# Splitting the first probability-value matmul step of each attention group into two column halves and re-spacing the accumulation steps

A Trainium2 kernel in raw Bass, reviewed for correctness before it was run.

## The reference

~~~python
import numpy as np
import jax
import jax.numpy as jnp
def _softmax(x, axis=-1):
    return jax.nn.softmax(x, axis=axis)
def _gelu(x):
    return jax.nn.gelu(x, approximate=True)
def _silu(x):
    return jax.nn.silu(x)
def _sigmoid(x):
    return jax.nn.sigmoid(x)
def _layernorm(x, axis=-1, eps=1e-05):
    m = jnp.mean(x, axis=axis, keepdims=True)
    v = jnp.var(x, axis=axis, keepdims=True)
    return (x - m) / jnp.sqrt(v + eps)
def _scatter_add(tgt, idx, src, axis=0):
    return tgt.at[idx].add(src)
def _segment_sum(src, seg, n):
    return jax.ops.segment_sum(src, seg, n)
kernel_name = 'mk_seq_postln_d1_jaxref_r8_0a2040'
def setup_inputs(seed: int=0):
    np.random.seed(seed)
    _w = jnp.asarray
    def _L0_attn_setup():
        import jax, jax.numpy as jnp
        import numpy as np
        N_HEAD = 16
        PAGE_SIZE = 32
        ROPE_THETA = 10000.0
        def _rope_tables(T, D, dtype):
            inv = 1.0 / ROPE_THETA ** (np.arange(0, D, 2, dtype=np.float32) / D)
            ang = np.outer(np.arange(T, dtype=np.float32), inv)
            return (jnp.asarray(np.cos(ang), dtype), jnp.asarray(np.sin(ang), dtype))
        def _apply_rope(x, cos, sin):
            x1 = x[..., 0::2]
            x2 = x[..., 1::2]
            c = cos[None, :, None, :]
            s = sin[None, :, None, :]
            out = jnp.stack([x1 * c - x2 * s, x1 * s + x2 * c], axis=-1)
            return out.reshape(x.shape)
        key = jax.random.key(seed)
        ks = jax.random.split(key, 6)
        B, T, E = (2, 256, 128)
        L = E // 2
        sc = lambda fan: 1.0 / np.sqrt(fan)
        return {'x': jax.random.normal(ks[0], (B, T, E), jnp.float32), 'wq': jax.random.normal(ks[1], (E, E), jnp.float32) * sc(E), 'w_down': jax.random.normal(ks[2], (E, L), jnp.float32) * sc(E), 'wk_up': jax.random.normal(ks[3], (L, E), jnp.float32) * sc(L), 'wv_up': jax.random.normal(ks[4], (L, E), jnp.float32) * sc(L), 'wo': jax.random.normal(ks[5], (E, E), jnp.float32) * sc(E)}
    _L0_attn_in = _L0_attn_setup()
    def _L0_ffn_setup():
        import jax, jax.numpy as jnp
        import numpy as np
        D, H, O, E, TOPK = (128, 512, 128, 8, 2)
        B, S = (4, 128)
        key = jax.random.key(seed)
        ks = jax.random.split(key, 12)
        std = 0.02
        return {'hidden_states': jax.random.normal(ks[0], (B, S, D), dtype=jnp.float32), 'norm_weight': jnp.ones((D,), dtype=jnp.float32), 'router_w': jax.random.normal(ks[1], (E, D), dtype=jnp.float32) * std, 'sw1': jax.random.normal(ks[2], (D, H), dtype=jnp.float32) * (1.0 / np.sqrt(D)), 'sb1': jnp.zeros((H,), dtype=jnp.float32), 'sw2': jax.random.normal(ks[3], (H, O), dtype=jnp.float32) * (1.0 / np.sqrt(H)), 'sb2': jnp.zeros((O,), dtype=jnp.float32), 'ew1': jax.random.normal(ks[4], (E, D, H), dtype=jnp.float32) * (1.0 / np.sqrt(D)), 'eb1': jnp.zeros((E, H), dtype=jnp.float32), 'ew2': jax.random.normal(ks[5], (E, H, O), dtype=jnp.float32) * (1.0 / np.sqrt(H)), 'eb2': jnp.zeros((E, O), dtype=jnp.float32)}
    _L0_ffn_in = _L0_ffn_setup()
    _d = {'L0_attn_x': _L0_attn_in['x'], 'L0_attn_wq': _L0_attn_in['wq'], 'L0_attn_w_down': _L0_attn_in['w_down'], 'L0_attn_wk_up': _L0_attn_in['wk_up'], 'L0_attn_wv_up': _L0_attn_in['wv_up'], 'L0_attn_wo': _L0_attn_in['wo'], 'L0_ffn_norm_weight': _L0_ffn_in['norm_weight'], 'L0_ffn_router_w': _L0_ffn_in['router_w'], 'L0_ffn_sw1': _L0_ffn_in['sw1'], 'L0_ffn_sb1': _L0_ffn_in['sb1'], 'L0_ffn_sw2': _L0_ffn_in['sw2'], 'L0_ffn_sb2': _L0_ffn_in['sb2'], 'L0_ffn_ew1': _L0_ffn_in['ew1'], 'L0_ffn_eb1': _L0_ffn_in['eb1'], 'L0_ffn_ew2': _L0_ffn_in['ew2'], 'L0_ffn_eb2': _L0_ffn_in['eb2']}
    _x0 = _d['L0_attn_x']
    _d['L0_attn_x'] = jax.random.normal(jax.random.fold_in(jax.random.key(seed), 1), (8, 512, 128), dtype=_x0.dtype)
    del _x0
    return _d
def reference(L0_attn_x, L0_attn_wq, L0_attn_w_down, L0_attn_wk_up, L0_attn_wv_up, L0_attn_wo, L0_ffn_norm_weight, L0_ffn_router_w, L0_ffn_sw1, L0_ffn_sb1, L0_ffn_sw2, L0_ffn_sb2, L0_ffn_ew1, L0_ffn_eb1, L0_ffn_ew2, L0_ffn_eb2):
    def _L0_attn_ref(x, wq, w_down, wk_up, wv_up, wo):
        import jax, jax.numpy as jnp
        import numpy as np
        N_HEAD = 16
        PAGE_SIZE = 32
        ROPE_THETA = 10000.0
        def _rope_tables(T, D, dtype):
            inv = 1.0 / ROPE_THETA ** (np.arange(0, D, 2, dtype=np.float32) / D)
            ang = np.outer(np.arange(T, dtype=np.float32), inv)
            return (jnp.asarray(np.cos(ang), dtype), jnp.asarray(np.sin(ang), dtype))
        def _apply_rope(x, cos, sin):
            x1 = x[..., 0::2]
            x2 = x[..., 1::2]
            c = cos[None, :, None, :]
            s = sin[None, :, None, :]
            out = jnp.stack([x1 * c - x2 * s, x1 * s + x2 * c], axis=-1)
            return out.reshape(x.shape)
        B, T, E = x.shape
        H = N_HEAD
        D = E // H
        q = (x @ wq).reshape(B, T, H, D)
        lat = x @ w_down
        k = (lat @ wk_up).reshape(B, T, H, D)
        v = (lat @ wv_up).reshape(B, T, H, D)
        cos, sin = _rope_tables(T, D, x.dtype)
        q = _apply_rope(q, cos, sin)
        k = _apply_rope(k, cos, sin)
        scale = 1.0 / jnp.sqrt(jnp.asarray(D, x.dtype))
        scores = jnp.einsum('bqhd,bkhd->bhqk', q, k) * scale
        pages = jnp.arange(T) // PAGE_SIZE
        allowed = pages[None, :] <= pages[:, None]
        scores = jnp.where(allowed[None, None], scores, jnp.finfo(scores.dtype).min)
        attn = jax.nn.softmax(scores, axis=-1)
        out = jnp.einsum('bhqk,bkhd->bqhd', attn, v).reshape(B, T, E)
        return out @ wo
    def _L0_ffn_ref(hidden_states, norm_weight, router_w, sw1, sb1, sw2, sb2, ew1, eb1, ew2, eb2):
        import jax, jax.numpy as jnp
        import numpy as np
        D, H, O, E, TOPK = (128, 512, 128, 8, 2)
        B, S = (4, 128)
        b, s, d = hidden_states.shape
        var = jnp.mean(jnp.square(hidden_states), axis=-1, keepdims=True)
        normed = hidden_states * jax.lax.rsqrt(var + 1e-08) * norm_weight
        shared = jnp.maximum(normed @ sw1 + sb1, 0.0) @ sw2 + sb2
        flat = normed.reshape(-1, d)
        T = flat.shape[0]
        probs = jax.nn.sigmoid(flat @ router_w.T)
        scores, idx = jax.lax.top_k(probs, TOPK)
        w = scores / (jnp.sum(scores, axis=-1, keepdims=True) + 1e-06)
        comb = jnp.zeros((T, E), dtype=flat.dtype)
        comb = comb.at[jnp.arange(T)[:, None], idx].add(w)
        h = jnp.maximum(jnp.einsum('td,edh->teh', flat, ew1) + eb1[None, :, :], 0.0)
        eo = jnp.einsum('teh,eho->teo', h, ew2) + eb2[None, :, :]
        routed = jnp.einsum('teo,te->to', eo, comb)
        return shared + routed.reshape(b, s, -1)
    x = L0_attn_x
    x = _layernorm(x + _L0_attn_ref(x, L0_attn_wq, L0_attn_w_down, L0_attn_wk_up, L0_attn_wv_up, L0_attn_wo), axis=-1)
    x = _layernorm(x + _L0_ffn_ref(x, L0_ffn_norm_weight, L0_ffn_router_w, L0_ffn_sw1, L0_ffn_sb1, L0_ffn_sw2, L0_ffn_sb2, L0_ffn_ew1, L0_ffn_eb1, L0_ffn_ew2, L0_ffn_eb2), axis=-1)
    return x
_drawn_inputs = setup_inputs
def setup_inputs(seed=0):
    import zlib
    import numpy as np
    out = dict(_drawn_inputs(seed))
    spreads = {'L0_ffn_norm_weight': (1.0, 0.2),
     'L0_ffn_sb1': (0.0, 0.1),
     'L0_ffn_sb2': (0.0, 0.1),
     'L0_ffn_eb1': (0.0, 0.1),
     'L0_ffn_eb2': (0.0, 0.1)}
    factors = {}
    for name, (base, spread) in spreads.items():
        noise = np.random.default_rng([zlib.crc32(name.encode()), seed]).standard_normal(out[name].shape)
        drawn = base * np.exp(spread * noise) if base else spread * noise
        out[name] = jnp.asarray(drawn.astype(out[name].dtype))
    for name, factor in factors.items():
        out[name] = (out[name] * factor).astype(out[name].dtype)
    return out
~~~

## The kernel before

This version passed the check below.

Parts that the change does not touch are left out, as marked.

~~~python
from contextlib import ExitStack
import numpy as np
import concourse.bass as bass
from concourse import mybir
F32 = mybir.dt.float32
BF16 = mybir.dt.bfloat16
F32R = mybir.dt.float32r
U32 = mybir.dt.uint32
ACT = mybir.ActivationFunctionType
ALU = mybir.AluOpType
AXIS_X = mybir.AxisListType.X
P = 128
N_HEAD = 16
PAGE = 32
ROPE_THETA = 10000.0
TOPK = 2
LN_EPS = 1e-5
RMS_EPS = 1e-8
TOPK_EPS = 1e-6
HALF = 64
PARTS = 3
RUNS = [(0, 0, 3), (0, 1, 2), (0, 2, 1)]
MASK_BIG = -1.0e38
# ... lines 24 to 30 left out
def due(starts, step, offset=0):
    return [b for b, first in starts.items() if first + offset == step]
def build(nc, x, xT_in, wq2, w_downT, wkv_up, wo, norm_weight, router_wT, sw1, sw2, sb2, b1T_in,
          ew1, ew2, eb2, rope_cos, rope_sin, stack_rows, ident_in, ident_bf_in,
          before_in, prior_in, region_in, thresholds_in, upto_in, tile_index_in, token_in, place_in, out):
    B, T, E = x.shape
    L = w_downT.shape[0]
    D = E // N_HEAD
    NE, _, H = ew1.shape
    assert E == P and D == 8 and T == 512
    QT = T // P
    NT = B * QT
    HT = H // P
    NP = N_HEAD // 2
    GH = 4
    NG = N_HEAD // GH
    PPB = P // PAGE
    N_MASK = QT * (PPB - 1)
    ROWS_CONST = PARTS + N_MASK
    ROW_TERM = PARTS
    ROW_MASK = ROW_TERM + D * sum(n for _, _, n in RUNS)
    PIECES = 2 * len(RUNS)
    DEPTH = ROW_MASK + N_MASK
    assert DEPTH <= HALF
    SCALE = 1.0 / float(np.sqrt(D))
    VW = 32
    PAIR = 2 * D
    SLOTS = 10
    LAG = 34
    NSTACK = 3
    FT = 2 * P
    ROWS = NT * P + FT
    N_TILES = NT * P * TOPK // FT + NE - 1
    MAX_E_TILES = NT * P // FT
    N_FULL = -(-((B - 2) * T * TOPK - NE * (FT - 1)) // FT)
    NBUF = 4
    NPROB = 14
    N_SHARED = NT // 2
    ROW_W = E + 4
    GROUPS = B * NG
    PER_B = NG * SLOTS
    PER_H = PER_B // 2
    END = GROUPS * SLOTS + LAG
    PROJECT = {(b, s): PER_B * b + (-52, -39)[s] for b in range(B) for s in range(2)}
    PROJECT[1, 1] = PROJECT[1, 0] + 6
    LOADS = {(b, s): PROJECT[b, s] + 13 for b in range(B) for s in range(2)}
    MAXIMA = {(b, half): PER_B * b + PER_H * (half + 1) for b in range(B) for half in range(2)}
    VALUES = {b: PER_B * b + 14 for b in range(B)}
    BASE = {b: LAG + PER_B * (b + 1) for b in range(B)}
    NAMES = ("heads0", "heads1", "attnT", "wo", "stats0", "stats1", "aggr", "norm", "xn", "token", "xnT", "low",
             "router", "gate", "above", "equal", "earlier", "either", "order", "chosen", "share", "total", "rank",
             "scaled", "row", "rows", "scatter")
    OFFSETS = dict.fromkeys(range(B - 3), (10, 11, 15, 18, 20, 21, 22, 26, 34, 39, 41, 44, 48, 64, 68, 69, 70, 71, 72,
# ... lines 84 to 92 left out
    LATE = (B - 2, B - 1)
    FINISH = {(name, b): BASE[b] + at for b in range(B) for name, at in zip(NAMES, OFFSETS[b], strict=True)}
    SCATTER = {(b, n): FINISH["scatter", b] + (2 * n if b < B - 3 else 2 * n // 3 if b == B - 1 else n)
               for b in range(B) for n in range(TOPK * QT)}
    SPLIT = {e: END + e // 2 for e in range(NE)}
    SPLIT_SHARED = END - PER_B
    CUM_FULL = FINISH["row", B - 3]
    PLAN_FULL, PLAN = END, FINISH["rows", B - 1] + 1
# ... lines 101 to 103 left out
    N_EARLY = len(units)
# ... lines 105 to 108 left out
    N_UNITS = len(units)
    assert N_UNITS == N_SHARED + N_TILES
    SUMS = END + place_of["routed", N_TILES - 1] + 5
    FINAL = {}
# ... lines 113 to 115 left out
    BIAS = {b: END + N_EARLY + 2 + 2 * b for b in range(B)}
    FIRST, LAST = PROJECT[0, 0], FINAL[B - 1] + 2
    def unit_at(n):
        return units[n] if 0 <= n < N_UNITS else (None, None)
    def finishing(name, step):
        return [b for b in range(B) if FINISH[name, b] == step]
# ... lines 122 to 128 left out
    for step in range(FIRST, LAST):
        X, sx, M, s = scores_at(step)
        to_act = [("exp", X * SLOTS + sx + i) for i in range(2)] if 0 <= X < GROUPS and sx % 2 == 0 else []
        to_dve = [max_key(M * SLOTS + s)] if 0 <= M < GROUPS and s % 2 == 0 else []
        to_act += [("maxima", b, half) for b, half in due(MAXIMA, step, 6)]
        to_act += [("values", b) for b in due(VALUES, step)]
# ... lines 135 to 151 left out
    RING_A = len([key for key in ring_a if key not in tail])
    RING_D = len([key for key in ring_d if key not in tail])
# ... lines 154 to 170 left out
    with ctx:
        def sb(name, shape, dt=F32, side="left"):
            return ctx.enter_context(nc.sbuf_tensor(name, shape, dt, side=side))
        def sem(name):
            return ctx.enter_context(nc.semaphore(name))
        psum = ctx.enter_context(nc.psum_tensor("psum", [P, 8, 512], F32))
        A_BANKS, D_PAIRS, PV_BANK, TURN_BANK, TAIL_BANK = (0, 1, 2), (3, 5), 7, 6, 7
# ... lines 178 to 201 left out
        W = H + HT * E
        Q_WORDS = K_WORDS = NP * T // 2
        S_WORDS = Q_WORDS + K_WORDS
        recycled = sb("recycled", [P, max(2 * S_WORDS, (NE + 1) * W)])
        w_sb = recycled[:, 0:(NE + 1) * W].rearrange("p (f w) -> p f w", w=W)
        FIRST_FFNS = S_WORDS // W
# ... lines 208 to 230 left out
        def asb(name, shape, dt=F32):
            return att.enter_context(nc.sbuf_tensor(name, shape, dt))
# ... lines 233 to 241 left out
        V_BLOCK = GH * VW + PAIR
        v_aug = [asb(f"v_aug{i}", [P, QT * 2, 2 * V_BLOCK]) for i in range(2)]
        v_of = [v[:, :, :].rearrange("p q (b w) -> p q b w", w=V_BLOCK)[:, :, :, 0:GH * VW]
                .rearrange("p q b (i c) -> p q b i c", c=VW) for v in v_aug]
        probs = asb("probs", [P, NPROB, T])
        xT = [asb(f"xT{i}", [P, T]) for i in range(NSTACK)]
# ... lines 248 to 283 left out
        scr_qk = nc.dram_tensor("scr_qk", [B, 2, PARTS * P, T], BF16, kind="Internal").ap()
        xs_dram = nc.dram_tensor("xs_dram", [NE * ROWS + FT, ROW_W], F32, kind="Internal").ap()
        ys_dram = nc.dram_tensor("ys_dram", [TOPK * NT * P + NBUF * FT, E], F32, kind="Internal").ap()
        scr_m = nc.dram_tensor("scr_m", [B, 2, PARTS * N_HEAD // 2, T], BF16, kind="Internal").ap()
# ... lines 288 to 301 left out
        s_mld = [sem(f"max_in{i}") for i in range(NSTACK)]
        s_pv, s_outT = sem("pv"), sem("outT")
        s_norm, s_mom, s_xn = (sem(n) for n in ("norm", "mom", "xn"))
        s_route, s_rows, s_place = sem("route"), sem("rows"), sem("place")
# ... lines 306 to 319 left out
        N_LATE = 16 * 12
        N_ROWS = 16 * 6
        def pool_did(*key):
            return s_pool, pooled[key] + 1
        def bank_of(*key):
            if key in tail:
                return psum[:, TAIL_BANK, :]
            if key in ring_a:
                return psum[:, A_BANKS[ring_a[key] % len(A_BANKS)], :]
            return pair_of_banks(*key)[:, 0, :]
        def pair_of_banks(*key):
            first = D_PAIRS[ring_d[key] % len(D_PAIRS)]
            return psum[:, first:first + 2, :]
        def full(*key):
            return (s_a_full, ring_a[key] + 1) if key in ring_a else (s_d_full, ring_d[key] + 1)
# ... lines 335 to 368 left out
        pair_of = lambda m: slice(2 * m, 2 * m + 2)
        rows_of = lambda dram, first: dram[bass.ds(first, FT), :].rearrange("(p j) e -> p j e", p=P)
        def memory_of_attention(engine):
            engine.wait_ge(s_pv, 4 * GROUPS)
            engine.wait_ge(s_mneg, 5 * 2 * B)
            engine.wait_ge(*done("maxima", B - 1, 1))
# ... lines 375 to 381 left out
        def stack_piece(b, s, n, pairs=slice(0, NP)):
            n, hp = divmod(n, 2)
            first = RUNS[n][s]
            i, r = b % NSTACK, HALF * hp + ROW_TERM + D * sum(run[2] for run in RUNS[:n])
            src = scr_qk[b, s].rearrange("(r h j) t -> h r j t", h=2, j=NP)[hp]
            return ((q_stack, k_stack)[s][i][r:r + D * RUNS[n][2], pairs, :].rearrange("d j t -> d (j t)"),
                    src[D * first:D * (first + RUNS[n][2]), pairs, :].rearrange("d j t -> d (j t)"))
        def first_stack(dma, s):
            for half in range(2):
# ... lines 391 to 393 left out
        def sync_program():
# ... lines 395 to 397 left out
            def place_rows(i):
                bf = lambda s, first, n: (stack_rows[s, first:first + n, :].bitcast(BF16).unsqueeze(1)
                                          .broadcast_to([n, NP, T]))
                for hp in range(2):
# ... lines 402 to 447 left out
            for step in range(FIRST, LAST):
# ... lines 449 to 461 left out
                for n in range(PIECES):
                    for b, s in due(LOADS, step, n):
                        if (b, s) != (0, 1):
                            if n == 0:
                                if s == 0 and b > 0:
                                    zero_rows(b)
                                sp.wait_ge(s_store[s], 16 * (b + 1))
# ... lines 469 to 480 left out
                if step == MAXIMA[1, 0] + 1:
                    place_rows(2)
                for n in range(len(late)):
                    if step == MAXIMA[1, 0] + 8 + n:
                        dma(*late[n]).then_inc(s_late, 16)
                for b in range(B):
                    if step == PER_B * b + 31:
                        dma(x_tok[:, b * QT:(b + 1) * QT, :], x[b].rearrange("(q p) e -> p q e", p=P)
                            ).then_inc(s_x[b], 16)
                if step == LAG + PER_B * (B - 2):
                    sp.wait_ge(*full("exp", PER_B * (B - 2) - 1))
                    load_weights([0], s_w_shared)
                    load_weights(range(1, FIRST_FFNS), s_weights)
                    load_weights(range(2 * FIRST_FFNS, NE + 1), s_weights)
                if step == LAG + PER_B * (B - 1):
                    sp.wait_ge(*full("exp", PER_B * (B - 1) - 1))
                    load_weights(range(FIRST_FFNS, 2 * FIRST_FFNS), s_weights)
                if step == END:
                    memory_of_attention(sp)
                    for u in range(NBUF):
                        load_tile(u)
                    dma(b2_rows[:, 0, :], sb2.rearrange("(a n) -> a n", a=1).broadcast_to([P, E])).then_inc(s_b2, 16)
                    dma(b2_rows[:, 1:, :], eb2.unsqueeze(0).broadcast_to([P, NE, E])).then_inc(s_b2, 16)
                if step == PLAN:
                    sp.wait_ge(s_padtile, 1)
                    dma(rows_of(xs_dram, NE * ROWS), pad[:, :, :]).then_inc(s_pad, 16)
                    sp.wait_ge(s_regend, 1)
                    for e_ in range(NE):
                        first = nc.sync.value_load(region_end[0:1, e_:e_ + 1], min_val=0, max_val=NE * ROWS - FT)
                        dma(rows_of(xs_dram, first), pad[:, :, :]).then_inc(s_pad, 16)
                kind, u = unit_at(step - END)
                if kind == "routed" and u + NBUF < N_TILES:
                    load_tile(u + NBUF)
            for r in range(NBUF):
                sp.wait_ge(s_ys[r], 16 * 2 * len(range(r, N_TILES, NBUF)))
            sp.wait_ge(s_w2, N_TILES)
            sp.wait_ge(s_wlo, NE)
            for b in range(B):
                for k in range(TOPK):
                    first = k * NT * P + b * T
                    dma(y_pair[:, b, k, :, :],
                        ys_dram[first:first + T, :].rearrange("(q p) e -> p q e", p=P)).then_inc(s_yin[b], 16)
            out_v = out.rearrange("b (q p) e -> b p q e", p=P)
            for b in range(B):
                sp.wait_ge(s_final, QT * (b + 1))
                dma(out_v[b], x_tok[:, b * QT:(b + 1) * QT, :]).then_inc(s_out, 16)
            sp.wait_ge(s_out, 16 * B)
        def tensor_program():
            mm, turn = nc.tensor.matmul, nc.tensor.transpose
            def exp_scores(G, s, i):
                b, g = divmod(G, NG)
                key = ("exp", G * SLOTS + s)
                plan = exp_plan(g, s)
                if i < len(plan):
                    h, kt, at = plan[i]
                    j, hp = divmod(h, 2)
                    rows = slice(HALF * hp, HALF * hp + DEPTH)
                    pe.wait_ge(*bank_free(*key))
                    pe.wait_ge(s_mld[b % NSTACK], maxima_of(b, g // 2))
                    ins = mm(bank_of(*key)[:, at:at + T - kt * P], k_stack[b % NSTACK][rows, j, kt * P:(kt + 1) * P],
                             q_stack[b % NSTACK][rows, j, kt * P:T], start=True, stop=True,
                             tile_position=(HALF * hp, 0))
                    if i == len(plan) - 1:
                        ins.then_inc(s_a_full, 1)
            def max_scores(G, s, i):
                b, g = divmod(G, NG)
                key = max_key(G * SLOTS + s)
                bank = pair_of_banks(*key)[:, s % 2, :]
                plan = max_plan(g, s)
                if i < len(plan):
                    h, qt, at = plan[i]
                    j, hp = divmod(h, 2)
                    rows = slice(HALF * hp, HALF * hp + DEPTH)
                    width = (qt + 1) * P
                    pe.wait_ge(*bank_free(*key))
                    pe.wait_ge(s_rows_in[b % NSTACK], N_ROWS)
                    if b == 0 and g < NG // 2:
                        pe.wait_ge(s_half, 16 * 2 * (PIECES + 1))
                    else:
                        pe.wait_ge(s_stack[b % NSTACK], load_of(b))
                    ins = mm(bank[:, at:at + width], q_stack[b % NSTACK][rows, j, qt * P:(qt + 1) * P],
                             k_stack[b % NSTACK][rows, j, 0:width], start=True, stop=True,
                             tile_position=(HALF * hp, 0))
                    if i == len(plan) - 1 and s % 2:
                        ins.then_inc(s_d_full, 1)
            def pv(G, kt):
                b, g = divmod(G, NG)
                a, second = divmod(g, 2)
                pe.wait_ge(*done("exp", G * SLOTS + {0: GH, 1: 2 * GH, 3: 2 * GH, 2: SLOTS}[kt] - 1))
                if kt == 0:
                    pe.wait_ge(s_outT, G // 2)
                    pe.wait_ge(*done("values", b))
                at = {0: (0, 0), 1: (GH, 0), 3: (GH, 3 * P)}
                for i in range(GH):
                    width = T - kt * P
                    s, c = (2 * GH + 1 - i % 2, 2 * P * (i // 2)) if kt == 2 else (at[kt][0] + (i ^ 1), at[kt][1])
                    window = GH * VW * second + VW * i
                    ins = mm(psum[VW * i:VW * (i + 1), PV_BANK, kt * P:T],
                             v_aug[b % 2][:, 2 * kt + a, window:window + VW],
                             probs[:, probs_at(G, s), c:c + width], start=(kt == 0 and not second),
                             stop=(kt == 2 and second == 1), skip_group_check=True, tile_position=(0, VW * i))
                ins.then_inc(s_pv, 1)
            def hidden(n, w, xh, xl):
                for i in range(2):
                    bank = psum[:, (2 * n + i) % 4, :]
                    pe.wait_ge(s_g, 2 * (n - 2) + i + 1)
                    for c in range(2):
                        at = slice((2 * i + c) * P, (2 * i + c + 1) * P)
                        dst = bank[:, c * FT:(c + 1) * FT]
                        mm(dst, w[:, 0, at], xh, start=True, stop=False)
                        mm(dst, w[:, 0, at], xl, start=False, stop=False)
                        ins = mm(dst, w[:, 1, at], xh, start=False, stop=True)
                    ins.then_inc(s_hid, 1)
            def project_out(n, w2):
                bank = psum[:, 4 + n % 2, :]
                pe.wait_ge(s_g, 2 * n + 2)
                pe.wait_ge(s_y, n - 1)
                for j in range(2):
                    for t4 in range(HT):
                        ins = mm(bank[:, j * P:(j + 1) * P], g_f[n % 2][:, t4, j * P:(j + 1) * P], w2[:, t4, :],
                                 start=(t4 == 0), stop=(t4 == HT - 1))
                ins.then_inc(s_o, 1)
            for step in range(FIRST, LAST):
                X, sx, M, s = scores_at(step)
                for i in range(2):
                    if 0 <= M < GROUPS and s % 2 == 0:
                        max_scores(M, s, i)
                        max_scores(M, s + 1, i)
                for i in range(2):
                    if 0 <= X < GROUPS and sx % 2 == 0:
                        exp_scores(X, sx, i)
                        exp_scores(X, sx + 1, i)
                if sx == 9 and 0 <= X < GROUPS:
                    pv(X, 0)
                for kt, at in ((1, 2), (3, 3), (2, 6)):
                    if sx == (at if X < GROUPS else 0) and 1 <= X <= GROUPS:
                        pv(X - 1, kt)
                for b, half in due(MAXIMA, step, 6):
                    key = ("maxima", b, half)
                    bank_bf = bank_of(*key).bitcast(BF16)
                    pe.wait_ge(*bank_free(*key))
                    pe.wait_ge(s_ident, 32)
                    pe.wait_ge(s_mneg, 5 * (2 * b + half + 1))
                    for j in range(QT):
                        ins = turn(bank_bf[0:PARTS * N_HEAD // 2, j * P:(j + 1) * P], m_parts[:, j, :], ident_bf[:, :])
                    ins.then_inc(s_a_full, 1)
                for b in due(VALUES, step):
                    key = ("values", b)
                    pe.wait_ge(*bank_free(*key))
                    pe.wait_ge(s_xT[b % NSTACK], 16 * (b // NSTACK + 1))
                    pe.wait_ge(*done("fold", 0))
                    for j in range(QT):
                        ins = mm(bank_of(*key)[:, j * P:(j + 1) * P], xT[b % NSTACK][:, j * P:(j + 1) * P],
                                 wkv_sb[:, 2, :], start=True, stop=True)
                    ins.then_inc(s_a_full, 1)
                if step == FIRST:
                    pe.wait_ge(s_wkv_in, 32)
                    mm(bank_of("fold", 0)[:, 0:3 * E], wd_in[:, :], wkv_in[:, :, :].rearrange("l k e -> l (k e)"),
                       start=True, stop=True).then_inc(s_a_full, 1)
                for b, s_ in due(PROJECT, step):
                    if s_ == 0:
                        pe.wait_ge(s_wq, 16)
                    else:
                        pe.wait_ge(*done("fold", 0))
                    pe.wait_ge(s_xT[b % NSTACK], 16 * (b // NSTACK + 1))
                    pe.wait_ge(*bank_free("project", b, s_))
                    for n in range(2):
                        ins = mm(pair_of_banks("project", b, s_)[:, n, :], (wq_sb, wkv_sb)[s_][:, n, :],
                                 xT[b % NSTACK][:, :], start=True, stop=True)
                    ins.then_inc(s_d_full, 1)
                for c in range(2):
                    for b in finishing(f"heads{c}", step):
                        key = heads_key(b, c)
                        bank = bank_of(*key) if key in tail else pair_of_banks(*key)[:, c, :]
                        pe.wait_ge(*bank_free(*key))
                        pe.wait_ge(s_outT, 2 * (b + 1))
                        for j in range(2):
                            at = (2 * c + j) * P
                            for a in range(2):
                                ins = turn(bank[:, (2 * j + a) * P:(2 * j + a + 1) * P],
                                           outT[:, a, at:at + P], ident[:, :])
                        if c or key in tail:
                            ins.then_inc(s_d_full, 1)
                for b in finishing("attnT", step):
                    key = ("attnT", b)
                    pe.wait_ge(*bank_free(*key))
                    pe.wait_ge(*done(*heads_key(b, 1)))
                    for j in range(QT):
                        ins = turn(bank_of(*key)[:, j * P:(j + 1) * P], attn[:, j, :], ident[:, :])
                    ins.then_inc(s_a_full, 1)
                for b in finishing("wo", step):
                    key = ("wo", b)
                    pe.wait_ge(*bank_free(*key))
                    pe.wait_ge(*done("attnT", b))
                    pe.wait_ge(s_late, N_LATE)
                    for j in range(QT):
                        ins = mm(bank_of(*key)[:, j * P:(j + 1) * P], attnT[:, j * P:(j + 1) * P],
                                 wo_sb[:, :], start=True, stop=True)
                    ins.then_inc(s_d_full, 1)
                for b in finishing("xnT", step):
                    key = ("xnT", b)
                    pe.wait_ge(*bank_free(*key))
                    pe.wait_ge(*xn_did(b))
                    for j in range(QT):
                        ins = turn(bank_of(*key)[:, j * P:(j + 1) * P], xn[b % 2][:, j, 0:E], ident[:, :])
                    ins.then_inc(s_a_full, 1)
                for b in finishing("router", step):
                    key = ("router", b)
                    pe.wait_ge(*bank_free(*key))
                    pe.wait_ge(s_setup, 1)
                    pe.wait_ge(*done("xnT", b))
                    for j in range(QT):
                        ins = mm(bank_of(*key)[:, j * NE:(j + 1) * NE], xnT[:, j * P:(j + 1) * P],
                                 rwT[:, :], start=True, stop=True)
                    ins.then_inc(s_a_full, 1)
                for b in finishing("rank", step):
                    key = ("rank", b)
                    ahead, total = bank_of(*key)[:, 0:QT * NE], bank_of(*key)[:, P:P + NE]
                    pe.wait_ge(*bank_free(*key))
                    pe.wait_ge(s_route, 18 * b + 8)
                    for j in range(QT):
                        mm(total, ones[:, :], chosen[:, QT - 1 + j, :], start=(j == 0), stop=(j == QT - 1))
                    for j in range(QT):
                        ins = mm(ahead, (prior if j == 0 else ones)[:, :],
                                 chosen[:, QT - 1 - j:2 * QT - 1 - j, :].rearrange("p q n -> p (q n)"),
                                 start=(j == 0), stop=(j == QT - 1))
# ... lines 707 to 709 left out
                if kind == "routed":
                    bank = psum[:, TURN_BANK, 0:FT]
                    pe.wait_ge(s_d_done, RING_D)
                    pe.wait_ge(s_xs[u % NBUF], 16 * (u // NBUF + 1))
# ... lines 714 to 735 left out
        def scalar_program():
            activate = nc.scalar.activation
            def relu(n, bias):
                for t4 in range(HT):
                    k, c = divmod(t4, 2)
                    act.wait_ge(s_hid, 2 * n + k + 1)
                    act.wait_ge(s_o, n - 1)
                    ins = activate(g_f[n % 2][:, t4, :], psum[:, (2 * n + k) % 4, c * FT:(c + 1) * FT],
                                   ACT.Relu, bias=bias(t4))
                    if c == 1:
                        ins.then_inc(s_g, 1)
            nc.scalar.dma_start(wq_sb[:, :, :], wq2).then_inc(s_wq, 16)
            for step in range(FIRST, LAST):
                X, sx, M, s = scores_at(step)
                if 0 <= X < GROUPS and sx % 2 == 0:
                    for n in (X * SLOTS + sx, X * SLOTS + sx + 1):
                        if n >= NPROB:
                            act.wait_ge(s_pv, pv_of_slot(*divmod(n - NPROB, SLOTS)))
                        act.wait_ge(*full("exp", n))
                        activate(probs[:, n % NPROB, :], bank_of("exp", n), ACT.Exp, scale=SCALE
                                 ).then_inc(s_a_done, 1)
                if sx == (6 if X < GROUPS else 0) and 1 <= X <= GROUPS and X % 2 == 0:
                    b, a = divmod(X // 2 - 1, 2)
                    act.wait_ge(s_pv, 4 * X)
                    if b >= 1:
                        act.wait_ge(*full(*heads_key(b - 1, 1)))
                    activate(outT[:, a, :], psum[:, PV_BANK, :], ACT.Copy).then_inc(s_outT, 1)
                for b, half in due(MAXIMA, step, 6):
                    act.wait_ge(*full("maxima", b, half))
# ... lines 765 to 768 left out
                for b in due(VALUES, step):
                    act.wait_ge(*full("values", b))
                    act.wait_ge(*pool_did("setup", 3))
                    act.wait_ge(s_pv, 4 * NG * (b - 1))
                    activate(v_of[b % 2][:, :, :, :, 0:D],
                             bank_of("values", b).rearrange("p (q b i d) -> p q b i d", q=2 * QT, b=2, d=D),
# ... lines 775 to 827 left out
                if kind == "routed":
                    memory_of_attention(act)
                    act.wait_ge(s_turn, u + 1)
                    if u >= 2:
                        act.wait_ge(s_hid, 2 * (place_of["routed", u - 2] + 1))
                    activate(x_hi[u % 2][:, :], psum[:, TURN_BANK, 0:FT], ACT.Copy
                             ).then_inc(s_xhi, 1)
                kind, u = unit_at(n)
# ... lines 836 to 847 left out
        def vector_program():
            v = nc.vector
            def plan_full_tiles():
# ... lines 851 to 865 left out
                v.tensor_tensor(passed[:, 0:n, :], index, per_tile(cum), ALU.is_ge).then_inc(s_plan, 1)
                v.tensor_scalar(left[:, :], cum[:, :], float(n), None, ALU.min).then_inc(s_plan, 1)
                dve.wait_ge(s_plan, 6)
                v.tensor_tensor(passed_n[:, 0:n, :], passed[:, 0:n, :], per_tile(n_tiles), ALU.mult).then_inc(s_plan, 1)
# ... lines 870 to 876 left out
                v.tensor_tensor(t_before[:, 0:n], tile_index[:, 0:n, 0], t_before[:, 0:n], ALU.subtract
                                ).then_inc(s_plan, 1)
                v.tensor_scalar(t_row[:, 0:n], t_expert[:, 0:n], float(ROWS), None, ALU.mult).then_inc(s_plan, 1)
                v.tensor_copy(table[:, 0, 0:n], t_expert[:, 0:n]).then_inc(s_plan, 1)
                dve.wait_ge(s_plan, 13)
# ... lines 882 to 885 left out
            def plan_other_tiles():
# ... lines 887 to 915 left out
                v.scalar_tensor_tensor(out=t_before[:, others], in0=tile_index[:, 0:n, 0], scalar=gone[:, 0:1],
                                       in1=t_before[:, others], op0=ALU.add, op1=ALU.subtract).then_inc(s_plan, 1)
                v.tensor_scalar(t_row[:, others], t_expert[:, others], float(ROWS), None, ALU.mult).then_inc(s_plan, 1)
                v.tensor_scalar(table[:, 0, others], t_expert[:, others], float(NE - 1), None, ALU.min
                                ).then_inc(s_plan, 1)
                dve.wait_ge(s_plan, 29)
                v.scalar_tensor_tensor(out=t_row[:, others], in0=t_before[:, others], scalar=float(FT),
                                       in1=t_row[:, others], op0=ALU.mult, op1=ALU.add).then_inc(s_plan, 1)
                dve.wait_ge(s_plan, 30)
                v.tensor_scalar(table[:, 1, others], t_row[:, others], float(NE * ROWS), None, ALU.min
                                ).then_inc(s_table, 1)
            expert = {}
# ... lines 928 to 933 left out
            for step in range(FIRST, LAST):
                if step == LAG + PER_B + 30:
                    dve.wait_ge(s_late, N_LATE)
                    v.tensor_scalar(rwT[:, :], rwT_raw[:, :], nw_col[:, 0:1], None, ALU.mult)
                    v.tensor_copy(filled[:, :], region[:, :]).then_inc(s_setup, 1)
                    for r in range(NBUF):
                        ins = v.tensor_scalar(spill[:, r, :], place[:, :], float(TOPK * NT * P + FT * r), None,
                                              ALU.add)
                    ins.then_inc(s_spill, 1)
                X, sx, M, s = scores_at(step)
                if 0 <= M < GROUPS and s % 2 == 0:
                    b, g = divmod(M, NG)
                    key = max_key(M * SLOTS + s)
# ... lines 947 to 1062 left out
                for b in finishing("gate", step):
                    dve.wait_ge(*done("router", b))
                    v.tensor_scalar(gate[:, :, :], gate[:, :, :], 1.0, None, ALU.add).then_inc(s_route, 1)
                    dve.wait_ge(s_route, 18 * b + 1)
                    v.reciprocal(gate[:, :, :], gate[:, :, :]).then_inc(s_route, 1)
# ... lines 1068 to 1084 left out
                for b in finishing("chosen", step):
                    dve.wait_ge(s_route, 18 * b + 7)
                    if b:
                        dve.wait_ge(*full("rank", b - 1))
                    v.tensor_scalar(chosen[:, QT - 1:, :], rank[:, :, :], float(TOPK), None, ALU.is_lt
                                    ).then_inc(s_route, 1)
                    for k in range(TOPK):
# ... lines 1092 to 1098 left out
                for b in finishing("total", step):
                    dve.wait_ge(s_route, 18 * b + 11)
                    v.tensor_tensor(gsum[:, :], share[:, 0, :], share[:, 1, :], ALU.add).then_inc(s_route, 1)
                    dve.wait_ge(s_route, 18 * b + 12)
                    v.tensor_scalar(gsum[:, :], gsum[:, :], TOPK_EPS, None, ALU.add).then_inc(s_route, 1)
                for b in finishing("scaled", step):
                    dve.wait_ge(s_route, 18 * b + 13)
# ... lines 1106 to 1167 left out
                kind, u = unit_at(n - 2)
                sums = psum[:, 4 + n % 2, 0:FT].rearrange("p (j e) -> p j e", j=2)
                if kind == "shared":
                    dve.wait_ge(s_o, n - 1)
# ... lines 1172 to 1183 left out
                if kind == "routed":
                    dve.wait_ge(s_xhi, u + 1)
                    v.tensor_tensor(x_lo[u % 2][:, :], psum[:, TURN_BANK, 0:FT],
                                    x_hi[u % 2][:, :].bitcast(F32), ALU.subtract).then_inc(s_xlo, 1)
                kind, u = unit_at(n - 2)
# ... lines 1189 to 1219 left out
                for b in due(FINAL, step):
# ... lines 1221 to 1230 left out
                    dve.wait_ge(s_comb, 9 * b + 9)
                    v.tensor_scalar(f_rstd[:, tiles_of(b)], f_moments[:, tiles_of(b), 1], LN_EPS, None, ALU.add)
                    v.tensor_scalar(f_shift[:, tiles_of(b)], f_moments[:, tiles_of(b), 0], -1.0, None, ALU.mult
                                    ).then_inc(s_fvar, 1)
        def gpsimd_program():
# ... lines 1236 to 1243 left out
            for step in range(FIRST, LAST):
# ... lines 1245 to 1264 left out
                for b in finishing("norm", step):
# ... lines 1266 to 1270 left out
                    if b == LATE[1]:
                        pool.wait_ge(*xn_did(b - 1))
                    g.tensor_scalar(rstd[:, :], var, LN_EPS, None, ALU.add).then_inc(s_pool, 1)
                    pool.wait_ge(s_pool, pooled["norm", b, next(at)])
                    g.tensor_tensor(rstd[:, :], rstd[:, :], minus_half[:, :], ALU.pow).then_inc(s_pool, 1)
# ... lines 1276 to 1286 left out
                    pool.wait_ge(s_pool, pooled["norm", b, next(at)])
                    g.tensor_scalar(rms[:, :], rms[:, :], RMS_EPS, None, ALU.add).then_inc(s_pool, 1)
                    pool.wait_ge(s_pool, pooled["norm", b, next(at)])
                    g.tensor_tensor(rms[:, :], rms[:, :], minus_half[:, :], ALU.pow).then_inc(s_pool, 1)
# ... lines 1291 to 1304 left out
                if kind == "routed":
                    pool.wait_ge(s_ready, u + 1)
                    pool.wait_ge(s_meta, 5 * u + 5)
                    for j in range(2):
                        g.indirect_dma_start(ys_dram, bass.IndirectOffsetOnAxis(y_row[u % NBUF][:, j:j + 1], 0),
                                             y_out[u % NBUF][:, j, :], None).then_inc(s_ys[u % NBUF], 16)
                for n in range(TOPK * QT):
                    for b in range(B):
                        if step == SCATTER[b, n]:
# ... lines 1314 to 1316 left out
                            g.indirect_dma_start(
                                xs_dram, bass.IndirectOffsetOnAxis(row_of[:, k, b * QT + j:b * QT + j + 1], 0),
                                xn[b % 2][:, j, :], None).then_inc(s_scatter[b % 2], 16)
                for b in due(BIAS, step):
                    pool.wait_ge(s_pool, len(pooled))
# ... lines 1322 to 1345 left out
_INS = ["L0_attn_x", "L0_attn_xT", "L0_attn_wq2", "L0_attn_w_downT", "L0_attn_wkv_up", "L0_attn_wo",
# ... lines 1347 to 1351 left out
def laid_out(inputs):
    x, wq, wk, wo = (inputs[f"L0_attn_{n}"] for n in ("x", "wq", "wk_up", "wo"))
    E = x.shape[2]
# ... lines 1355 to 1357 left out
    return dict(inputs) | {
# ... lines 1359 to 1363 left out
        "L0_ffn_router_wT": inputs["L0_ffn_router_w"].T,
        "L0_ffn_b1T": np.concatenate([inputs["L0_ffn_sb1"][None], inputs["L0_ffn_eb1"]]).reshape(-1, P).T,
    }
def shape_constants(T, E, n_expert, n_token):
    D = E // N_HEAD
# ... lines 1369 to 1391 left out
    thresholds = np.broadcast_to(2 * P * np.arange(n_token // (2 * P)), (n_expert, n_token // (2 * P)))
    tile_index = np.broadcast_to(np.arange(n_tiles)[:, None], (n_tiles, n_expert))
    return [rope_cos, rope_sin, stack_rows, np.eye(P, dtype=np.float32),
            bf16(np.eye(P)), wide(e[None, :] < e[:, None]),
            prior, wide(e * n_rows), wide(thresholds), wide(e[None, :] <= e[:, None]), wide(tile_index),
            np.arange(n_token, dtype=np.float32).reshape(-1, P).T,
            np.arange(2 * P, dtype=np.float32).reshape(P, 2)]
def kernel(**inputs):
# ... lines 1400 to 1405 left out
    def give(name, a):
        a = _np.ascontiguousarray(a)
        arrays[name] = a
        args.append(nc.dram_tensor(name, a.shape, _mybir.dt.from_np(a.dtype), kind="ExternalInput").ap())
# ... lines 1410 to 1412 left out
    B, T, E = inputs["L0_attn_x"].shape
    for i, a in enumerate(shape_constants(T, E, inputs["L0_ffn_ew1"].shape[0], B * T)):
        give(f"const_{i}", a)
    args.append(nc.dram_tensor("out", (B, T, E), F32, kind="ExternalOutput").ap())
# ... lines 1417 to 1420 left out
~~~

## The change

The change spreads the probability-times-value work of each head group more evenly over the TensorE schedule. The widest step, key tile 0 over all 512 queries, is issued as two 256-column halves: one at slot 8 of its own group and one at slot 0 of the next. Key tile 3 moves from slot 3 to slot 4, so the four later pieces fall on slots 0, 2, 4 and 6. `s_pv` still rises four times per group, because the first half signals nothing.

~~~diff
--- before.py
+++ after.py
@@ -562,25 +562,28 @@
                              k_stack[b % NSTACK][rows, j, 0:width], start=True, stop=True,
                              tile_position=(HALF * hp, 0))
                     if i == len(plan) - 1 and s % 2:
                         ins.then_inc(s_d_full, 1)
-            def pv(G, kt):
+            def pv(G, kt, half=None):
                 b, g = divmod(G, NG)
                 a, second = divmod(g, 2)
                 pe.wait_ge(*done("exp", G * SLOTS + {0: GH, 1: 2 * GH, 3: 2 * GH, 2: SLOTS}[kt] - 1))
                 if kt == 0:
                     pe.wait_ge(s_outT, G // 2)
                     pe.wait_ge(*done("values", b))
                 at = {0: (0, 0), 1: (GH, 0), 3: (GH, 3 * P)}
                 for i in range(GH):
-                    width = T - kt * P
+                    width = T - kt * P if half is None else T // 2
+                    first = kt * P if half is None else half * T // 2
                     s, c = (2 * GH + 1 - i % 2, 2 * P * (i // 2)) if kt == 2 else (at[kt][0] + (i ^ 1), at[kt][1])
                     window = GH * VW * second + VW * i
-                    ins = mm(psum[VW * i:VW * (i + 1), PV_BANK, kt * P:T],
+                    c += first - kt * P
+                    ins = mm(psum[VW * i:VW * (i + 1), PV_BANK, first:first + width],
                              v_aug[b % 2][:, 2 * kt + a, window:window + VW],
                              probs[:, probs_at(G, s), c:c + width], start=(kt == 0 and not second),
                              stop=(kt == 2 and second == 1), skip_group_check=True, tile_position=(0, VW * i))
-                ins.then_inc(s_pv, 1)
+                if half != 0:
+                    ins.then_inc(s_pv, 1)
             def hidden(n, w, xh, xl):
                 for i in range(2):
                     bank = psum[:, (2 * n + i) % 4, :]
                     pe.wait_ge(s_g, 2 * (n - 2) + i + 1)
@@ -609,13 +612,13 @@
                 for i in range(2):
                     if 0 <= X < GROUPS and sx % 2 == 0:
                         exp_scores(X, sx, i)
                         exp_scores(X, sx + 1, i)
-                if sx == 9 and 0 <= X < GROUPS:
-                    pv(X, 0)
-                for kt, at in ((1, 2), (3, 3), (2, 6)):
+                if sx == 8 and 0 <= X < GROUPS:
+                    pv(X, 0, 0)
+                for kt, half, at in ((0, 1, 0), (1, None, 2), (3, None, 4), (2, None, 6)):
                     if sx == (at if X < GROUPS else 0) and 1 <= X <= GROUPS:
-                        pv(X - 1, kt)
+                        pv(X - 1, kt, half)
                 for b, half in due(MAXIMA, step, 6):
                     key = ("maxima", b, half)
                     bank_bf = bank_of(*key).bitcast(BF16)
                     pe.wait_ge(*bank_free(*key))
~~~

## The check

The check is the build for the chip, then a run in the instruction-level simulator with its race detector on. The run must end, and the outputs must be finite and agree with the reference within bounds. The ways it can end:

A. it passes
B. a data race: two accesses to the same memory (SBUF, PSUM or DRAM) that nothing orders, a PSUM bank conflict among them
C. a semaphore race: a wait that different increments can meet, or an increment or clear that is not ordered with a wait and can change what the wait sees
D. deadlock or hang: instructions wait on each other for ever, whether the build finds the cycle, the simulator stops, or the run times out
E. NaN or inf turns up in an output or on the way
F. wrong values: finite, but they differ from the reference by more than the check allows
G. a read of memory that was never written or still holds another tile's data, or an access out of bounds
H. the build refuses the kernel: no space, an operand or instruction that the hardware rules do not allow, or a check of the builder such as low-precision accumulation
I. the chip stops the program with an error

## The review, before the run

**Semaphore counts.** `if half != 0: ins.then_inc(s_pv, 1)` gives one increment each for key tile 0 (second half), 1, 3 and 2. That is four per group in the old order. `4 * X`, `4 * GROUPS`, `4 * NG * (b - 1)` and `pv_of_slot` keep their meaning. The silent first half precedes the signalling half on the same engine, as the unsignalled matmuls of the loop already did.

**Probability slots.** With `NPROB = 14`, exp slots 4 and 5 of group X+1 reuse slots 0 and 1 of group X. The second half releases these at slot 0. Slots 8 and 9 reuse slots 4 and 5, released by key tile 3, now at slot 4. Each release is issued on TensorE before the score matmuls that depend on it through the three A banks. No cycle is found.

**PSUM reuse against the ScalarE copy.** Both halves have `kt == 0`, so both wait `s_outT >= G // 2`. The copy is at slot 6 of even X, after key tile 2 of X-1, and the first half is at slot 8. The write is ordered after the read. The copy's `heads_key(b - 1, 1)` wait is met much earlier for the offsets shown (11, against the new position 28).

**Tail.** At X = GROUPS, slot 0 runs half 1, then key tiles 1, 3 and 2. Nothing is skipped or doubled.

**Indices.** For half 1, `first = 256`, `width = 256` and `c = 0 + 256`. Output and probability columns agree. With `half=None` the shift is zero. Shapes, tile positions and bank size are legal.

**Accumulation flags: the place that deserves the least trust.** The flag is still `start=(kt == 0 and not second)`. For an even group, both halves now carry it. By the Trainium skill's PSUM page, a starting matmul clears the written-bits over the whole 2 KiB bank in each quadrant it writes, not just over its own columns. Both halves write `PV_BANK` in the same quadrant `VW * i`.

Trace one pair of groups in one quadrant:

- Even group, half 0: data in columns 0:256, bits set there.
- Even group, half 1, `start=True`: all bits cleared, then bits set on 256:512. Data in 0:256 remains but its bits are clear.
- Key tile 1, no start, columns 128:512: 128:256 is overwritten, so the key tile 0 contribution is lost. 256:512 accumulates correctly.
- Key tiles 3 and 2 touch only 384:512 and 256:512, and accumulate correctly.
- Odd group, half 0, no start, columns 0:256: bits on 0:128 are still clear, so this overwrites too.

The last step is the worst. The odd group's window is `GH * VW * second + VW * i`, that is 128 + 32i, against a block stride of `V_BLOCK = 144`. Its data therefore lands 16 rows lower in each 32-row window, and its upper 16 rows multiply padding meant to be zero. This relies on adding zero to the even group's result. Overwriting instead replaces the even group's numerators and softmax sums with zero for queries 0 to 127.

Normalisation is in omitted lines, but the softmax sum must be divided out. A zero sum gives 0/0 or 0 times infinity, hence NaN in the attention output. It then passes through `wo`, the residual and the layer norm. Queries 128 to 255 would merely be finite and wrong.

The old version issued one 512-column start per quadrant, so every later piece found its bits set. `skip_group_check=True` silences the group check on this bank, so that check should not object. The second half should have started only if it were the first matmul in that bank; without the flag, it would find its bits clear or set according to the first half's clear.

**What could soften it.** If the simulator cleared bits only over the written columns, the arithmetic would be right and the kernel would pass. If the normalisation guards a zero sum, the result would be finite but wrong.

Chances: A 15%, B 3%, C 1%, D 3%, E 55%, F 20%, G 1%, H 2%, I 0%.

Forecast: E

## The result

The version produced NaN or inf.

~~~text
NonfiniteError: rsum has 8192 nonfinite elements, 12.5%
~~~

## The repair

A later version passed the same check. Against the failing version:

~~~diff
--- before.py
+++ after.py
@@ -557,38 +557,35 @@
                     if b == 0 and g < NG // 2:
                         pe.wait_ge(s_half, 16 * 2 * (PIECES + 1))
                     else:
                         pe.wait_ge(s_stack[b % NSTACK], load_of(b))
                     ins = mm(bank[:, at:at + width], q_stack[b % NSTACK][rows, j, qt * P:(qt + 1) * P],
                              k_stack[b % NSTACK][rows, j, 0:width], start=True, stop=True,
                              tile_position=(HALF * hp, 0))
                     if i == len(plan) - 1 and s % 2:
                         ins.then_inc(s_d_full, 1)
-            def pv(G, kt, half=None):
+            def pv(G, kt):
                 b, g = divmod(G, NG)
                 a, second = divmod(g, 2)
                 pe.wait_ge(*done("exp", G * SLOTS + {0: GH, 1: 2 * GH, 3: 2 * GH, 2: SLOTS}[kt] - 1))
                 if kt == 0:
                     pe.wait_ge(s_outT, G // 2)
                     pe.wait_ge(*done("values", b))
                 at = {0: (0, 0), 1: (GH, 0), 3: (GH, 3 * P)}
                 for i in range(GH):
-                    width = T - kt * P if half is None else T // 2
-                    first = kt * P if half is None else half * T // 2
+                    width = T - kt * P
                     s, c = (2 * GH + 1 - i % 2, 2 * P * (i // 2)) if kt == 2 else (at[kt][0] + (i ^ 1), at[kt][1])
                     window = GH * VW * second + VW * i
-                    c += first - kt * P
-                    ins = mm(psum[VW * i:VW * (i + 1), PV_BANK, first:first + width],
+                    ins = mm(psum[VW * i:VW * (i + 1), PV_BANK, kt * P:T],
                              v_aug[b % 2][:, 2 * kt + a, window:window + VW],
                              probs[:, probs_at(G, s), c:c + width], start=(kt == 0 and not second),
                              stop=(kt == 2 and second == 1), skip_group_check=True, tile_position=(0, VW * i))
-                if half != 0:
-                    ins.then_inc(s_pv, 1)
+                ins.then_inc(s_pv, 1)
             def hidden(n, w, xh, xl):
                 for i in range(2):
                     bank = psum[:, (2 * n + i) % 4, :]
                     pe.wait_ge(s_g, 2 * (n - 2) + i + 1)
                     for c in range(2):
                         at = slice((2 * i + c) * P, (2 * i + c + 1) * P)
                         dst = bank[:, c * FT:(c + 1) * FT]
                         mm(dst, w[:, 0, at], xh, start=True, stop=False)
                         mm(dst, w[:, 0, at], xl, start=False, stop=False)
@@ -607,23 +604,23 @@
                 X, sx, M, s = scores_at(step)
                 for i in range(2):
                     if 0 <= M < GROUPS and s % 2 == 0:
                         max_scores(M, s, i)
                         max_scores(M, s + 1, i)
                 for i in range(2):
                     if 0 <= X < GROUPS and sx % 2 == 0:
                         exp_scores(X, sx, i)
                         exp_scores(X, sx + 1, i)
-                if sx == 8 and 0 <= X < GROUPS:
-                    pv(X, 0, 0)
-                for kt, half, at in ((0, 1, 0), (1, None, 2), (3, None, 4), (2, None, 6)):
+                if sx == 9 and 0 <= X < GROUPS:
+                    pv(X, 0)
+                for kt, at in ((1, 0), (3, 2), (2, 4)):
                     if sx == (at if X < GROUPS else 0) and 1 <= X <= GROUPS:
-                        pv(X - 1, kt, half)
+                        pv(X - 1, kt)
                 for b, half in due(MAXIMA, step, 6):
                     key = ("maxima", b, half)
                     bank_bf = bank_of(*key).bitcast(BF16)
                     pe.wait_ge(*bank_free(*key))
                     pe.wait_ge(s_ident, 32)
                     pe.wait_ge(s_mneg, 5 * (2 * b + half + 1))
                     for j in range(QT):
                         ins = turn(bank_bf[0:PARTS * N_HEAD // 2, j * P:(j + 1) * P], m_parts[:, j, :], ident_bf[:, :])
                     ins.then_inc(s_a_full, 1)
~~~

## Which parts matter

Each of these was run through the same check:

- only the part of the repair at lines 575 to 580 (from `width = T - kt * P if half is None else T // 2`) of the failing version: gave wrong values ("output 0 (8, 512, 128): relative error 6.110e-02 (under 2e-2 is asked for); farthest at (7, 474, 44): -1.4234381914138794 for 0.011307820677757263")
- only the part of the repair at lines 584 to 585 (from `if half != 0:`) of the failing version: failed with a data race ("PsumBankConflict: PSUM bank conflict (core 0): Activation READ(psum) and the earlier PE WRITE(psum) both use PSUM bank 7, partitions 0-31, and nothing orders them: the earlier instruction is PE instruction #208 and engine Activation is only synchronized with PE instructions through #207. Two engines may not access one 2048-byte PSUM bank within the same 32-partition quadrant at the same time, reads included and whether or not their bytes overlap (here partitions 0-31 on PE and 0-127 on Activation): the bank is one single-ported RAM per partition and the ")
- only the part of the repair at lines 616 to 620 (from `if sx == 8 and 0 <= X < GROUPS:`) of the failing version: passed the check

## Why

**The fault.** `pv(X, 0, 0)` and the later `(0, 1, 0)` entry split key tile 0 into two matmuls per quadrant. Both still use `start=(kt == 0 and not second)`. In an even group (`second == 0`) both halves therefore start. They write the same bank, `PV_BANK`, and the same 32-partition quadrant, `VW * i`. The Trainium skill's page "PSUM — Partial Sum Buffer" states that a starting matmul clears the written-bits of the whole 2 KiB bank in that quadrant, not only those of its own columns. The data stays but its bits are gone, and the next non-starting matmul on those columns overwrites it.

**Order of events for one pair of groups, in one quadrant:**

1. Even, half 0 starts and writes columns 0:256.
2. Even, half 1 starts, clears every bit, and sets bits on 256:512 only.
3. Even, key tile 1 does not start and writes 128:512. It overwrites 128:256 and adds on 256:512.
4. Even, key tiles 3 and 2 add on 384:512 and 256:512.
5. Odd, half 0 does not start and writes 0:256. Bits on 0:128 are still clear, so it overwrites there.

In step 5, `window = GH * VW * second + VW * i` gives 128 + 32i, while the odd block begins at `V_BLOCK` = 144. The odd group's data lands in rows 16 to 31 of each quadrant. Rows 0 to 15, which hold the even group's result, get the product with padding, which must be zero since the passing version adds it there. For queries 0 to 127 the even group's numerators and softmax sum become zero, and a reciprocal of that sum is infinite. Queries 128 to 255 of even groups lose key tile 0 and stay finite.

**The message.** One query tile in four, times one group in two, is 1/8, or 12.5%. The declaration and computation of `rsum` are not printed, nor is the part of `v_aug` that would yield the softmax sums, so its role as the reciprocal of a sum held in those rows is inferred.

**What the part runs decide.**

- The call sites alone (616 to 620) pass. No call then passes `half`, so key tile 0 is again one 512-column matmul with one start per quadrant. This cures the fault. The other two parts become dead-code cleanup.
- The width and column lines alone (575 to 580) remove the NaN but give wrong values. Both calls then write all 512 columns. In even groups the second start rewrites the same values. In odd groups key tile 0 is added twice. For queries 0 to 127 the doubling cancels in the ratio; for later queries it does not. The worst element, query 474, fits. This run keeps the new slots 8, 0, 2, 4, 6, so the spacing does not cause the NaN.
- The increment lines alone (584 to 585) raise `s_pv` five times per group. ScalarE's `act.wait_ge(s_pv, 4 * X)` is then met early and the copy reads bank 7 beside matmul writes. That race comes from the partial repair; the `half != 0` guard was right.

**A smaller repair, not run.** Keep the split and start only the first half: `start=(kt == 0 and not second and half != 1)`. Half 1 would then find its bits clear, overwrite its columns and set their bits.

**Not settled.** No run changed the start flag alone. The repair's slots 9, 0, 2, 4 were run only together with the return to one unsplit matmul.

## On a chip

It would do the same harm: the Trainium skill's page "PSUM — Partial Sum Buffer" reports, as measured on trn2, that the clear covers the whole bank in each written quadrant and that no error is raised. The even groups' results for queries 0 to 127 would be overwritten there too, and the output would be non-finite or wrong without any chip error, the reciprocal being inferred.

## The review in hindsight

The forecast of E was right, for the cause the runs support. The deciding step was to trace the written-bits through one pair of groups after noting that "For an even group, both halves now carry it". Carrying that on to "Odd group, half 0, no start" and the 128 + 32i window against `V_BLOCK` = 144 turned a lost partial sum into an exact zero, which separates E from F. The tool's 12.5% agrees with the predicted quarter of the queries in half of the groups. The review's finding that four increments per group is correct is borne out by the race that appeared when the `half != 0` guard was removed alone.

One sentence is loose: without the flag, half 1 "would find its bits clear or set according to the first half's clear". The first half has just cleared the whole bank in that quadrant, so those bits are clear and half 1 would overwrite, which makes the smaller repair definite on paper.

## What to carry to other kernels

When one matmul that opens an accumulation group is split by columns, check which pieces carry the start flag in each bank and quadrant. A second start there clears the written-bits of the first piece's columns, and the next accumulating matmul on those columns overwrites them instead of adding. Trace the bits column range by column range to the end of the group, including matmuls that are meant to add zero. Check the completion count as well, since one extra increment per group can let a reader into the bank early.
